# Selective state-space layer with gated residual, followed by a top-two expert layer

A Trainium2 kernel in raw Bass, and a series of changes to it. Each change is traced through the code, then its result is given.

The kernel handles the batch in two groups of 512 tokens, and each group passes a selective scan over 16 states, a gated residual, a router and nine experts of four column slots each. The tensor engine spreads the B and C rows and does the projections, transposes and expert products; the scalar engine makes decays, tanh gates and the high halves of float32r splits. The vector engine runs the scans, the routing and the expert sums, while GpSimd adds up most of the states and writes the low halves of the splits. Group 1's scan is interleaved with group 0's first expert slots, and buffers such as `hid`, `w_hi` and the PSUM banks alternate by parity. All order between engines comes from counting semaphores, several of them seeded at the start so that the first waits pass.

## The inputs

The reference program's inputs, by name, type and shape:

~~~text
x: float32 [4, 256, 256]
ctx_1024: float32 [4, 256, 128]
L0_xattn_in_proj_w: float32 [256, 128]
L0_xattn_conv_w: float32 [256, 4]
L0_xattn_conv_b: float32 [256]
L0_xattn_x_proj_w: float32 [40, 256]
L0_xattn_dt_proj_w: float32 [256, 8]
L0_xattn_dt_proj_b: float32 [256]
L0_xattn_A_log: float32 [256, 16]
L0_xattn_D: float32 [256]
L0_ffn_wg: float32 [8, 256]
L0_ffn_gate_w: float32 [8, 256, 512]
L0_ffn_up_w: float32 [8, 256, 512]
L0_ffn_down_w: float32 [8, 512, 256]
L0_ffn_shared_gate_w: float32 [256, 512]
L0_ffn_shared_up_w: float32 [256, 512]
L0_ffn_shared_down_w: float32 [512, 256]
~~~

## The kernel

This version passes the check below. Parts that the changes do not touch are left out, as marked.

~~~python
from contextlib import ExitStack
import concourse.bass as bass
from concourse import mybir
F32 = mybir.dt.float32
F32R = mybir.dt.float32r
BF16 = mybir.dt.bfloat16
I32 = mybir.dt.int32
ALU = mybir.AluOpType
ACT = mybir.ActivationFunctionType
AX_X = mybir.AxisListType.X
P = 128
B = 4
L = 256
TL = L // P
G = 2
GB = B // G
T = GB * L
TT = T // P
DM = 128
H = 256
KH = H // P
NS = 16
DR = 8
DC = 4
I = 512
E = 8
EPS = 1e-5
IC = I // P
X = E + 1
SLOTS = X * IC
UNITS = NS * KH
PAIR = 2 * IC
MATS = 3
MAT_COLS = KH * I
GATE, UP, DOWN = range(MATS)
SUMS_AHEAD = (2, 1)
BC = 2 * NS
PARTS = 3
XP = PARTS * BC + DR
SEED = 0x5F3759DF
CUTS = (2, 4, 6)
EARLY = NS // 4
PAIRS = E // 2
assert UNITS == (E // 2) * PAIR and (I // P) * H == MAT_COLS
C_INW = 0
C_TAPS = C_INW + H
C_IDENT = C_TAPS + DC * H
C_RANK = C_IDENT + P
C_SEL = C_RANK + E
C_CONVB = C_SEL + BC + 1
C_DTB = C_CONVB + KH
C_ALOG = C_DTB + KH
C_D = C_ALOG + KH * NS
C_XPW = C_D + KH
C_WG = C_XPW + KH * XP
C_END = C_WG + KH * E
def build(nc, x, ctx_t, params, dt_w, weights, out):
    with ExitStack() as stack:
        def sb(name, shape, dt=F32):
            return stack.enter_context(nc.sbuf_tensor(name, shape, dt))
        def ps(name, shape):
            return stack.enter_context(nc.psum_tensor(name, shape, F32))
        def sem(name):
            return stack.enter_context(nc.semaphore(name))
# ... lines 65 to 133 left out
        in_wk_done = sem("in_wk_done")
        w_in = [sem(f"w_in{m}") for m in range(MATS)]
        setup_pool, setup_exp, setup_dve = sem("setup_pool"), sem("setup_exp"), sem("setup_dve")
        conv_done = sem("conv_done")
        conv_taken = sem("conv_taken")
        u_done = sem("u_done")
        xdbl_done = sem("xdbl_done")
        dt_rows_done = sem("dt_rows_done")
        rows_hi_done = sem("rows_hi_done")
        rows_done = sem("rows_done")
        dtp_done = sem("dtp_done")
        abs_done = sem("abs_done")
        step_exp_done = sem("step_exp_done")
        step_w_done = sem("step_w_done")
        ln_done = sem("ln_done")
        step_rest_done = sem("step_rest_done")
        step_log_done = sem("step_log_done")
        delta_done = sem("delta_done")
        du_done = sem("du_done")
        z_done = sem("z_done")
        tanh_z_done = sem("tanh_z_done")
        gate2_done = sem("gate2_done")
        acc_ready = sem("acc_ready")
        yg_done = sem("yg_done")
        yt_done = sem("yt_done")
        x2_done = sem("x2_done")
        x2t_done = sem("x2t_done")
        x2_s_done = sem("x2_s_done")
        x2_hi_done = sem("x2_hi_done")
        x2_lo_done = sem("x2_lo_done")
        logits_done = sem("logits_done")
        shifted = sem("shifted")
        exp_done = sem("exp_done")
        out_stored = sem("out_stored")
        pre_link = sem("pre_link")
        post_link = sem("post_link")
        b_done = sem("b_done")
        c_done = sem("c_done")
        decay_done = sem("decay_done")
        drive_done = [sem(f"drive_done{k}") for k in range(KH)]
        b_taken = sem("b_taken")
# ... lines 175 to 188 left out
        def split_job(r, last):
            at = r % IC
            if at == IC - 1 and last < 1:
                return 2, GATE
            if at < 2 and last < 2:
                return 1, UP + at
            return None
        @block.sync
        def _(sp):
# ... lines 198 to 209 left out
            def load(n, e, m):
                sp.dma_start(w_raw[m][:, :], weights[e, m]).then_inc(w_in[m], 16)
            for m in range(MATS):
                load(0, 0, m)
            for first, end in ((1, X), (X, G * X)):
                with sp.Fori(first, end) as n:
                    for m in range(MATS):
                        sp.wait_ge(split_done, (n - 1) * MATS + m + 1)
                        load(n, n if first == 1 else n - X, m)
            for g in range(G):
# ... lines 220 to 224 left out
        def _(pe):
# ... lines 226 to 238 left out
            def x_proj(g):
                if g > 0:
                    pe.wait_ge(dt_rows_done, g)
                    pe.wait_ge(rows_done, g)
                for k in range(KH):
                    pe.wait_ge(u_done, g * KH + k + 1)
                    mm = nc.tensor.matmul(ps_up[0][0:XP, :], xp_w[:, k, :], u[g][:, k, :],
                                          start=(k == 0), stop=(k == KH - 1))
                mm.then_inc(xdbl_done, 1)
            def dt_proj(g):
                pe.wait_ge(dt_rows_done, g + 1)
                for k in range(KH):
                    if g > 0:
                        pe.wait_ge(abs_done, (g - 1) * KH + k + 1)
                    nc.tensor.matmul(ps_gate[k][:, :], dtw[:, k * P:(k + 1) * P], dt_rows[:, :],
                                     start=True, stop=True).then_inc(dtp_done, 1)
            def spread(g, n, bank, first, done):
                nc.tensor.matmul(bank[:, :], sel[:, bass.ds(n + first, 1)].to_broadcast([PARTS * BC, P]),
                                 rows[g][:, :], start=True, stop=True).then_inc(done, 1)
            def spread_b(g, n):
                pe.wait_ge(drive_done[1], g * NS + n + 1)
                if g == 0:
                    pe.wait_ge(b_taken, n + 1)
                else:
                    pe.wait_ge(drive_done[0], g * NS + n + 1)
                spread(g, n, ps_b, 0, b_done)
            def spread_c(g, n):
                pe.wait_ge(part_done, g * UNITS + n * KH + 2)
                spread(g, n, ps_c, NS, c_done)
            def sum_init():
                pe.wait_ge(acc_ready, 1)
                nc.tensor.matmul(ps_sum[:, :], ident, u[0][:, 0, :], start=True, stop=True, skip_group_check=True)
            def sum_unit(n, odd):
                pe.wait_ge(part_done, n * KH + 3)
                nc.tensor.matmul(ps_sum[:, :], ident, part_odd[:, :] if odd else part[0][:, :], start=False,
                                 stop=True, skip_group_check=True).then_inc(sum_done[0], 1)
            def states_of_0(first, end):
                with pe.Fori(0, (end - first) // 2) as m:
                    for odd in (1, 0):
                        n = m * 2 + (first + 1 - odd)
                        spread_c(0, n)
                        spread_b(0, n + 1)
                        sum_unit(n - 1, 1 - odd)
            def spreads(g, first, end):
                with pe.Fori(first, end) as n:
                    spread_b(g, n)
                    spread_c(g, n)
            def transpose_y(g):
                pe.wait_ge(yg_done, g + 1)
                for b in range(GB):
                    bank = ps_post[g][b][:, :].rearrange("p (t h) -> p t h", t=TL)
                    for t in range(TL):
                        for k in range(KH):
                            at = b * L + t * P
                            mm = nc.tensor.transpose(bank[:, t, k * P:(k + 1) * P], yg[:, k, at:at + P], ident)
                mm.then_inc(yt_done, 1)
            def transpose_x2(g):
                pe.wait_ge(x2_done, g + 1)
                for k in range(KH):
                    for t in range(TT):
                        mm = nc.tensor.transpose(ps_post[g][k][:, t * P:(t + 1) * P], x2[:, t, k * P:(k + 1) * P], ident)
                mm.then_inc(x2t_done, 1)
            def logits(g):
                pe.wait_ge(x2_s_done, g + 1)
                for t in range(TT):
                    for k in range(KH):
                        mm = nc.tensor.matmul(ps_logits[g][:, t * E:(t + 1) * E], x2_s[:, k, t * P:(t + 1) * P],
                                              wg[:, k, :], start=(t == 0 and k == 0), stop=(k == KH - 1),
                                              skip_group_check=True)
                mm.then_inc(logits_done, 1)
            def gate_up(g, p, r):
                c, at, i = g * SLOTS + p * PAIR + r, r % IC, (r // IC + g) % 2
                if at == 0:
                    pe.wait_ge(split_done, expert(g, p, r) * MATS + UP + 1)
                pe.wait_ge(hid_done, c + 1)
                for bank, m in ((ps_gate[r % 2], GATE), (ps_up[r % 2], UP)):
                    todo = [(w, act, k) for w, act in ((w_hi, x2_hi), (w_hi, x2_lo), (w_lo, x2_hi)) for k in range(KH)]
                    for n, (w, act, k) in enumerate(todo):
                        col = k * I + at * P
                        mm = nc.tensor.matmul(bank[:, :], w[i][m][:, col:col + P], act[g][:, k, :],
                                              start=(n == 0), stop=(n == len(todo) - 1))
                mm.then_inc(gu_done, 1)
            def down(g, p, r):
                c, at, i = g * SLOTS + p * PAIR + r, r % IC, (r // IC + g) % 2
                if at == 0:
                    pe.wait_ge(split_done, expert(g, p, r) * MATS + DOWN + 1)
                    pe.wait_ge(y_taken, expert(g, p, r) + 1)
                pe.wait_ge(hid_lo_done, c + 3)
                for t in range(TT):
                    for n, (h, w) in enumerate(((hid_hi, w_hi), (hid_hi, w_lo), (hid_lo, w_hi))):
                        mm = nc.tensor.matmul(ps_y[t // 2][:, t % 2, :], h[r % 2][:, t * P:(t + 1) * P],
                                              w[i][DOWN][:, at * H:(at + 1) * H],
                                              start=(at == 0 and n == 0 and t % 2 == 0),
                                              stop=(at == IC - 1 and n == 2), skip_group_check=True)
                mm.then_inc(down_done, 1)
            def expert(g, p, r):
                return g * X + p * 2 + r // IC
            def pair(g, p, states):
                for r in range(PAIR):
                    ahead = states and r % KH == 1
                    n = EARLY + p * (PAIR // KH) + (r + 1) // KH
                    if ahead:
                        spread_b(1, n)
                    gate_up(g, p, r + 2)
                    if ahead:
                        spread_c(1, n)
                    down(g, p, r)
            pe.wait_ge(setup_pool, 1)
# ... lines 347 to 354 left out
            pe.wait_ge(setup_pool, 4)
            spreads(0, 0, 1)
            convolve(1, [1])
            spread_b(0, 1)
            sum_init()
            states_of_0(1, CUTS[0] + 1)
            x_proj(1)
            states_of_0(CUTS[0] + 1, CUTS[1] + 1)
            dt_proj(1)
            states_of_0(CUTS[1] + 1, NS - 1)
            spread_c(0, NS - 1)
            pe.wait_ge(rows_done, G)
            pe.wait_ge(b_taken, NS + 1)
            spread_b(1, 0)
            sum_unit(NS - 2, 0)
            sum_unit(NS - 1, 1)
            spread_c(1, 0)
            pe.wait_ge(abs_done, G * KH)
            spreads(1, 1, 2)
            transpose_y(0)
            spreads(1, 2, EARLY - 1)
            transpose_x2(0)
            spread_b(1, EARLY - 1)
            logits(0)
            spread_c(1, EARLY - 1)
            pe.wait_ge(x2_lo_done, 1)
            gate_up(0, 0, 0)
            spreads(1, EARLY, EARLY + 1)
            gate_up(0, 0, 1)
            for g in range(G):
                pair(g, 0, states=g == 0)
                with pe.Fori(1, PAIRS - 1) as p:
                    pair(g, p, states=g == 0)
                for r in range(PAIR):
                    gate_up(g, PAIRS - 1, r + 2)
                    down(g, PAIRS - 1, r)
                    if g == 0 and r == 0:
                        transpose_y(1)
                    if g == 0 and r == 5:
                        transpose_x2(1)
                    if g == 0 and r == 7:
                        logits(1)
                for r in range(IC):
                    if r < 2:
                        gate_up(g, PAIRS, r + 2)
                    elif g + 1 < G:
                        if r == 2:
                            pe.wait_ge(x2_lo_done, g + 2)
                        gate_up(g + 1, 0, r - 2)
                    down(g, PAIRS, r)
        @block.scalar
        def _(act):
            def take_conv(g):
                for k in range(KH):
                    act.wait_ge(conv_done, g * KH + k + 1)
                    if g > 0:
                        act.wait_ge(delta_done, (g - 1) * KH + k + 1)
                    bank = ps_y[k][:, :, :].rearrange("p t h -> p (t h)")
                    nc.scalar.activation(conv_h[:, k, :], bank, ACT.Identity, bias=convb[:, k:k + 1], scale=0.5)
                    nc.scalar.activation(tanh_u[:, k, :], bank, ACT.Tanh, bias=convb[:, k:k + 1],
                                         scale=0.5).then_inc(conv_taken, 1)
            def take_z(g):
                act.wait_ge(z_done, g + 1)
                nc.scalar.activation(tanh_z[:, :, :], z[:, :, :], ACT.Tanh, scale=0.5).then_inc(tanh_z_done, 1)
            def take_rows(g):
                act.wait_ge(xdbl_done, g + 1)
                nc.scalar.copy(dt_rows[:, :], ps_up[0][PARTS * BC:XP, :]).then_inc(dt_rows_done, 1)
                nc.scalar.copy(rows[g][:, :], ps_up[0][0:PARTS * BC, :]).then_inc(rows_hi_done, 1)
# ... lines 423 to 435 left out
            def unit_decay(g, n, k):
                v = g * UNITS + n * KH + k
                act.wait_ge(scan_done, v + 1)
                dst = decay[k][:, :, 1:L]
                nc.scalar.activation(dst, delta[g][:, k, :].rearrange("p (b l) -> p b l", b=GB)[:, :, 1:L], ACT.Exp,
                                     scale=a_neg[:, k, bass.ds(n, 1)]).then_inc(decay_done, 1)
            def take_b(n):
                act.wait_ge(b_done, n + 1)
                act.wait_ge(drive_done[0], n + 1)
                nc.scalar.copy(b_row[:, :], ps_b[:, :]).then_inc(b_taken, 1)
            def decays(g, first, end):
                act.wait_ge(delta_done, (g + 1) * KH)
                with act.Fori(first, end) as n:
                    if g == 0:
                        take_b(n)
                    for k in range(KH):
                        unit_decay(g, n, k)
            def take_x2(g):
                act.wait_ge(x2t_done, g + 1)
                for k in range(KH):
                    ins = nc.scalar.copy(x2_s[:, k, :], ps_post[g][k][:, :])
                ins.then_inc(x2_s_done, 1)
                act.wait_ge(x2_s_done, g + 1)
                nc.scalar.copy(x2_hi[g][:, :, :], x2_s[:, :, :]).then_inc(x2_hi_done, 1)
            def router_exp(g):
                act.wait_ge(shifted, g + 1)
                nc.scalar.activation(prob[:, :, :], logit[:, :, :], ACT.Exp).then_inc(exp_done, 1)
            def split_hi(n, i, m):
                act.wait_ge(w_in[m], (n + 1) * 16)
                if not (isinstance(n, int) and n < 2):
                    if m == DOWN:
                        act.wait_ge(down_done, (n - 1) * IC + 2)
                    else:
                        act.wait_ge(gu_done, (n - 1) * IC)
                nc.scalar.copy(w_hi[i][m][:, :], w_raw[m][:, :]).then_inc(w_hi_done, 1)
            def gate_tanh(g, q, r):
                act.wait_ge(gu_done, g * SLOTS + q + 1)
                nc.scalar.activation(tanh_g[r % 2][:, :], ps_gate[r % 2][:, :], ACT.Tanh, scale=0.5).then_inc(tanh_done, 1)
            def round_hid(g, q, r):
                c = g * SLOTS + q
                act.wait_ge(hid_done, c + 3)
                act.wait_ge(down_done, c + 1)
                nc.scalar.copy(hid_hi[r % 2][:, :], hid[r % 2][:, :]).then_inc(hid_hi_done, 1)
            def slot(g, p, r, last=0, units=False):
                gate_tanh(g, p * PAIR + r, r)
                if units:
                    unit_decay(1, EARLY + p * (PAIR // KH) + r // KH, r % KH)
                round_hid(g, p * PAIR + r, r)
                if split_job(r, last):
                    ahead, m = split_job(r, last)
                    split_hi(g * X + p * 2 + r // IC + ahead, (r // IC + ahead + g) % 2, m)
# ... lines 487 to 528 left out
        def _(pool):
            nc.gpsimd.memset(ctx_sb[:, :, 0:DC - 1], 0.0).then_inc(setup_pool, 1)
            for i in range(2):
                nc.gpsimd.memset(decay[i][:, :, 0:1], 0.0).then_inc(setup_pool, 1)
            pool.wait_ge(par_in, 32)
            nc.gpsimd.tensor_copy(sel[:, :], par[0:PARTS * BC, C_SEL:C_CONVB]).then_inc(setup_pool, 1)
            for k in range(KH):
                pool.sem_inc(sum_done[k], SUMS_AHEAD[k])
                pool.sem_inc(drive_done[k], 1)
            pool.sem_inc(hid_lo_done, 2)
            def start_sum(g):
                pool.wait_ge(xdbl_done, g + 1)
                pool.wait_ge(du_done, (g + 1) * KH)
                nc.gpsimd.tensor_tensor(u[g][:, :, :], u[g][:, :, :], d_skip.unsqueeze(2).to_broadcast([P, KH, T]),
                                        ALU.mult).then_inc(acc_ready, 1)
                pool.wait_ge(acc_ready, g + 1)
            def first_drive(n):
                pool.wait_ge(b_taken, n + 2)
                pool.wait_ge(scan_done, n * KH + 1)
                nc.gpsimd.tensor_tensor(drive[0][:, :], du[0][:, 0, :], b_row[:, :], ALU.mult).then_inc(drive_done[0], 1)
            def add_unit(g, n, k):
                pool.wait_ge(part_done, g * UNITS + n * KH + k + 3)
                pool.wait_ge(sum_done[k], g * NS + n + SUMS_AHEAD[k])
                nc.gpsimd.tensor_tensor(u[g][:, k, :], u[g][:, k, :], part[k][:, :], ALU.add).then_inc(sum_done[k], 1)
            def states_of_0(first, end):
                with pool.Fori(first, end) as n:
                    first_drive(n + 1)
                    add_unit(0, n, 1)
            def sums(g, first, end):
                with pool.Fori(first, end) as n:
                    for k in range(KH):
                        add_unit(g, n, k)
            def split_lo(n, i, m):
                pool.wait_ge(w_hi_done, n * MATS + m + 1)
                nc.gpsimd.tensor_tensor(w_lo[i][m][:, :], w_raw[m][:, :], w_hi[i][m][:, :].bitcast(F32),
                                        ALU.subtract).then_inc(split_done, 1)
            def rest_hid(g, q, r):
                pool.wait_ge(hid_hi_done, g * SLOTS + q + 1)
                nc.gpsimd.tensor_tensor(hid_lo[r % 2][:, :], hid[r % 2][:, :], hid_hi[r % 2][:, :].bitcast(F32),
                                        ALU.subtract).then_inc(hid_lo_done, 1)
            def rest_x2(g):
                pool.wait_ge(x2_hi_done, g + 1)
                nc.gpsimd.tensor_tensor(x2_lo[g][:, :, :], x2_s[:, :, :], x2_hi[g][:, :, :].bitcast(F32),
                                        ALU.subtract).then_inc(x2_lo_done, 1)
            def slot(g, p, r, last=0, units=False):
                rest_hid(g, p * PAIR + r, r)
                if split_job(r, last):
                    ahead, m = split_job(r, last)
                    split_lo(g * X + p * 2 + r // IC + ahead, (r // IC + ahead + g) % 2, m)
                if units:
                    add_unit(1, EARLY + p * (PAIR // KH) + r // KH, r % KH)
            for m in range(MATS):
                split_lo(0, 0, m)
            start_sum(0)
            first_drive(0)
            states_of_0(0, CUTS[1])
            split_lo(1, 1, GATE)
            states_of_0(CUTS[1], NS - 1)
            start_sum(1)
            add_unit(0, NS - 1, 1)
            sums(1, 0, 2)
            rest_x2(0)
            sums(1, 2, EARLY)
            for g in range(G):
                for r in range(PAIR):
                    slot(g, 0, r, units=g == 0)
                with pool.Fori(1, PAIRS - 1) as p:
                    for r in range(PAIR):
                        slot(g, p, r, units=g == 0)
                for r in range(PAIR):
                    slot(g, PAIRS - 1, r, last=g * (r // IC))
                    if g == 0 and r == 6:
                        rest_x2(1)
                for r in range(IC):
                    slot(g, PAIRS, r, last=2 * g)
        @block.vector
        def _(dve):
            links = {}
            def link(ins, chain):
                links[chain.name] = links.get(chain.name, 0) + 1
                ins.then_inc(chain, 1)
                dve.wait_ge(chain, links[chain.name])
            def pre(ins):
                link(ins, pre_link)
            def post(ins):
                link(ins, post_link)
            def rsqrt(step):
                y = yi[:, :].bitcast(F32)
                step(nc.vector.tensor_scalar(ve[:, :], mv[:, :, 1], EPS, None, ALU.add))
                step(nc.vector.tensor_scalar(yi[:, :], ve[:, :].bitcast(I32), 1, None, ALU.logical_shift_right))
                step(nc.vector.tensor_scalar(yi[:, :], yi[:, :], -1.0, float(SEED), ALU.mult, ALU.add))
                for _ in range(3):
                    step(nc.vector.scalar_tensor_tensor(out=nr[:, :], in0=y, scalar=-0.5, in1=y, op0=ALU.mult,
                                                        op1=ALU.mult))
                    step(nc.vector.tensor_tensor(nr[:, :], nr[:, :], ve[:, :], ALU.mult))
                    step(nc.vector.scalar_tensor_tensor(out=y, in0=nr[:, :], scalar=1.5, in1=y, op0=ALU.add,
                                                        op1=ALU.mult))
            def moments(g, step):
                for t in range(TT):
                    ins = nc.vector.bn_stats(stats[:, t, :], x_sb[:, g * GB + t // TL, t % TL, :])
                step(ins)
                for t in range(TT):
                    ins = nc.vector.bn_aggr(mv[:, t, :], stats[:, t, :])
                step(ins)
            def normed(g, dst):
                for t in range(TT):
                    ins = nc.vector.tensor_scalar(dst(t), x_sb[:, g * GB + t // TL, t % TL, :], mv[:, t, 0:1],
                                                  yi[:, t:t + 1].bitcast(F32), ALU.subtract, ALU.mult)
                return ins
            def pre_norm(g):
                if g > 0:
                    dve.wait_ge(gate2_done, g)
                normed(g, lambda t: z[:, t % TL, (t // TL) * L:(t // TL + 1) * L]).then_inc(z_done, 1)
            def pre_u(g):
                for k in range(KH):
                    dve.wait_ge(conv_taken, g * KH + k + 1)
                    nc.vector.scalar_tensor_tensor(out=u[g][:, k, :], in0=tanh_u[:, k, :], scalar=1.0,
                                                   in1=conv_h[:, k, :], op0=ALU.add, op1=ALU.mult).then_inc(u_done, 1)
            def pre_gate(g):
                dve.wait_ge(tanh_z_done, g + 1)
                nc.vector.scalar_tensor_tensor(out=gate2[g][:, :, :], in0=tanh_z[:, :, :], scalar=1.0,
                                               in1=z[:, :, :], op0=ALU.add, op1=ALU.mult).then_inc(gate2_done, 1)
            def pre_rows(g):
                a, b, c = (slice(n * BC, (n + 1) * BC) for n in range(PARTS))
                dve.wait_ge(rows_hi_done, g + 1)
                nc.vector.tensor_tensor(row_rest[c, :], ps_up[0][c, :], rows[g][c, :], ALU.subtract)
                pre(nc.vector.tensor_tensor(rows[g][b, :], ps_up[0][b, :], rows[g][b, :], ALU.subtract))
                pre(nc.vector.tensor_copy(row_mid[c, :], row_rest[c, :]))
                nc.vector.tensor_tensor(rows[g][c, :], row_rest[c, :], row_mid[c, :],
                                        ALU.subtract).then_inc(rows_done, 1)
            def pre_step(g):
                halves = [(k, g * KH + k + 1) for k in range(KH)]
                for k, count in halves:
                    dve.wait_ge(step_exp_done, count)
                    nc.vector.tensor_scalar(step_w[:, k, :], step_e[:, k, :], 1.0, None, ALU.add).then_inc(step_w_done, 1)
                for k, count in halves:
                    dve.wait_ge(step_w_done, count)
# ... lines 666 to 673 left out
                for k, count in halves:
                    dve.wait_ge(step_log_done, count)
                    nc.vector.scalar_tensor_tensor(out=delta[g][:, k, :], in0=step_v[:, k, :], scalar=0.0,
                                                   in1=step_e[:, k, :], op0=ALU.max, op1=ALU.add).then_inc(delta_done, 1)
                for k, count in halves:
                    dve.wait_ge(delta_done, count)
                    nc.vector.tensor_tensor(du[g][:, k, :], delta[g][:, k, :], u[g][:, k, :],
                                            ALU.mult).then_inc(du_done, 1)
            def unit_drive(g, n, k):
                if g == 0:
                    dve.wait_ge(b_taken, n + 2)
                else:
                    dve.wait_ge(b_done, NS + n + 1)
                dve.wait_ge(scan_done, g * UNITS + n * KH + k + 1)
                nc.vector.tensor_tensor(drive[k][:, :], du[g][:, k, :], ps_b[:, :], ALU.mult).then_inc(drive_done[k], 1)
            def unit_scan(g, n, k):
                v = g * UNITS + n * KH + k
                dve.wait_ge(drive_done[k], g * NS + n + 2)
                dve.wait_ge(decay_done, v + 1)
                dve.wait_ge(part_done, v + 1)
                nc.vector.tensor_tensor_scan(state[k][:, :], decay[k][:, :, :].rearrange("p b l -> p (b l)"),
                                             drive[k][:, :], 0.0, ALU.mult, ALU.add).then_inc(scan_done, 1)
            def unit_part(g, n, k, odd=0):
                dve.wait_ge(c_done, g * NS + n + 1)
                dve.wait_ge(scan_done, g * UNITS + n * KH + k + 3)
                dve.wait_ge(sum_done[k], g * NS + n + (1 if g == 0 else SUMS_AHEAD[k]))
                dst = part_odd if odd and k == 0 else part[k]
                nc.vector.tensor_tensor(dst[:, :], state[k][:, :], ps_c[:, :], ALU.mult).then_inc(part_done, 1)
            def units_of_0(first, end):
                dve.wait_ge(du_done, KH)
                with dve.Fori(0, (end - first) // 2) as m:
                    for odd in range(2):
                        n = m * 2 + (first + odd)
                        unit_drive(0, n, 1)
                        for k in range(KH):
                            unit_scan(0, n, k)
                        for k in range(KH):
                            unit_part(0, n, k, odd)
            def units_of_1(first, end):
                dve.wait_ge(du_done, G * KH)
                with dve.Fori(first, end) as n:
                    for step in (unit_drive, unit_scan, unit_part):
                        for k in range(KH):
                            step(1, n, k)
            def post_gate(g):
                for k in range(KH):
                    dve.wait_ge(sum_done[k], (g + 1) * NS + SUMS_AHEAD[k])
                    y = ps_sum[:, :] if (g, k) == (0, 0) else u[g][:, k, :]
                    ins = nc.vector.scalar_tensor_tensor(out=yg[:, k, :], in0=y, scalar=0.5, in1=gate2[g][:, k, :],
                                                         op0=ALU.mult, op1=ALU.mult)
                ins.then_inc(yg_done, 1)
            def post_add(g):
                dve.wait_ge(yt_done, g + 1)
                for b in range(GB):
                    xb = x_sb[:, g * GB + b].rearrange("p t h -> p (t h)")
                    ins = nc.vector.tensor_tensor(xb, xb, ps_post[g][b][:, :], ALU.add)
                post(ins)
            def post_norm(g):
                normed(g, lambda t: x2[:, t, :]).then_inc(x2_done, 1)
            def wide(ap):
                return ap.unsqueeze(2).to_broadcast([P, TT, E])
            ranks = rank.unsqueeze(1).to_broadcast([P, TT, E])
            top, total, first, second, mark, share = (small[:, n, :] for n in range(6))
            def route_exp(g):
                dve.wait_ge(logits_done, g + 1)
                lg = ps_logits[g][:, 0:TT * E].rearrange("p (t e) -> p t e", t=TT)
                post(nc.vector.tensor_reduce(top, lg, AX_X, ALU.max))
                nc.vector.tensor_tensor(logit[:, :, :], lg, wide(top), ALU.subtract).then_inc(shifted, 1)
            def route_first(g):
                dve.wait_ge(exp_done, g + 1)
                post(nc.vector.tensor_reduce(total, prob[:, :, :], AX_X, ALU.add))
                post(nc.vector.reciprocal(total, total))
                post(nc.vector.tensor_tensor(prob[:, :, :], prob[:, :, :], wide(total), ALU.mult))
                post(nc.vector.tensor_reduce(first, prob[:, :, :], AX_X, ALU.max))
                post(nc.vector.tensor_tensor(pick[:, :, :], prob[:, :, :], wide(first), ALU.is_equal))
                post(nc.vector.tensor_tensor(pick[:, :, :], pick[:, :, :], ranks, ALU.mult))
                post(nc.vector.tensor_reduce(mark, pick[:, :, :], AX_X, ALU.max))
                post(nc.vector.tensor_tensor(pick[:, :, :], ranks, wide(mark), ALU.is_equal))
            def route_second(g):
                post(nc.vector.scalar_tensor_tensor(out=rest[:, :, :], in0=pick[:, :, :], scalar=-2.0,
                                                    in1=prob[:, :, :], op0=ALU.mult, op1=ALU.add))
                post(nc.vector.tensor_reduce(second, rest[:, :, :], AX_X, ALU.max))
                post(nc.vector.tensor_tensor(pick2[:, :, :], rest[:, :, :], wide(second), ALU.is_equal))
                post(nc.vector.tensor_tensor(pick2[:, :, :], pick2[:, :, :], ranks, ALU.mult))
                post(nc.vector.tensor_reduce(mark, pick2[:, :, :], AX_X, ALU.max))
                post(nc.vector.tensor_tensor(pick2[:, :, :], ranks, wide(mark), ALU.is_equal))
            def route_weights(g):
                post(nc.vector.tensor_tensor(share, first, second, ALU.add))
                post(nc.vector.tensor_scalar(share, share, 2.0, None, ALU.mult))
                post(nc.vector.reciprocal(share, share))
                post(nc.vector.tensor_tensor(pick[:, :, :], pick[:, :, :], pick2[:, :, :], ALU.add))
                post(nc.vector.tensor_tensor(pick[:, :, :], pick[:, :, :], prob[:, :, :], ALU.mult))
                post(nc.vector.tensor_tensor(wts[g][:, :, :], pick[:, :, :], wide(share), ALU.mult))
            def gate_mul(g, q, r):
                dve.wait_ge(tanh_done, g * SLOTS + q + 1)
                dve.wait_ge(hid_done, g * SLOTS + q + 2)
                nc.vector.scalar_tensor_tensor(out=gated[:, :], in0=tanh_g[r % 2][:, :], scalar=1.0,
                                               in1=ps_gate[r % 2][:, :], op0=ALU.add, op1=ALU.mult).then_inc(gated_done, 1)
            def up_mul(g, q, r):
                dve.wait_ge(gated_done, g * SLOTS + q + 1)
                dve.wait_ge(hid_lo_done, g * SLOTS + q + 1)
                nc.vector.tensor_tensor(hid[r % 2][:, :], gated[:, :], ps_up[r % 2][:, :], ALU.mult).then_inc(hid_done, 1)
            def add_expert(g, e):
                dve.wait_ge(down_done, g * SLOTS + e * IC + IC + 2)
                for t in range(TT):
                    weight = 0.5 if isinstance(e, int) and e == E else wts[g][:, t, bass.ds(e, 1)]
                    xt = x_sb[:, g * GB + t // TL, t % TL, :]
                    ins = nc.vector.scalar_tensor_tensor(out=xt, in0=ps_y[t // 2][:, t % 2, :], scalar=weight,
                                                         in1=xt, op0=ALU.mult, op1=ALU.add)
                ins.then_inc(y_taken, 1)
            def slot(g, p, r, units=False):
                unit = (1, EARLY + p * (PAIR // KH) + r // KH, r % KH)
                gate_mul(g, p * PAIR + r, r)
                if units:
                    unit_drive(*unit)
                up_mul(g, p * PAIR + r, r)
                if r % IC == 1:
                    if isinstance(p, int) and p == 0 and r == 1:
                        if g > 0:
                            add_expert(g - 1, E)
                    else:
                        add_expert(g, p * 2 + r // IC - 1)
                if units:
                    unit_scan(*unit)
                    unit_part(*unit)
            dve.wait_ge(conv_w_in, 16)
            for k in range(KH):
                half = slice(k * P, (k + 1) * P)
                nc.vector.tensor_tensor(in_wk[:, :, half], taps[:, :, half],
                                        in_w[:, half].unsqueeze(1).to_broadcast([P, DC, P]),
                                        ALU.mult).then_inc(in_wk_done, 1)
            dve.wait_ge(par_in, 32)
            nc.vector.tensor_scalar(convb[:, :], par[:, C_CONVB:C_DTB], 0.5, None, ALU.mult).then_inc(setup_dve, 1)
            dve.wait_ge(setup_exp, 1)
            nc.vector.tensor_scalar(a_neg[:, :, :], a_neg[:, :, :], -1.0, None, ALU.mult).then_inc(setup_dve, 1)
            for s, n in ((hid_done, 2), (down_done, 2), (scan_done, 2), (part_done, 2), (y_taken, 1)):
                dve.sem_inc(s, n)
# ... lines 811 to 819 left out
            pre_rows(0)
            pre_gate(0)
            pre_step(0)
            pre_norm(1)
            units_of_0(0, CUTS[0])
            pre_u(1)
            units_of_0(CUTS[0], CUTS[1])
            pre_rows(1)
            units_of_0(CUTS[1], CUTS[2])
            pre_step(1)
            units_of_0(CUTS[2], NS)
            units_of_1(0, 1)
            post_gate(0)
            units_of_1(1, 2)
            post_add(0)
            moments(0, post)
            rsqrt(post)
            post_norm(0)
            units_of_1(2, EARLY)
            pre_gate(1)
            route_exp(0)
            route_first(0)
            route_second(0)
            route_weights(0)
            for g in range(G):
                for r in range(PAIR):
                    slot(g, 0, r, units=g == 0)
                    if g == 1 and r == 0:
                        route_weights(1)
                with dve.Fori(1, PAIRS - 1) as p:
                    for r in range(PAIR):
                        slot(g, p, r, units=g == 0)
                for r in range(PAIR):
                    slot(g, PAIRS - 1, r)
                    if g == 0 and r == 0:
                        post_gate(1)
                    if g == 0 and r == 1:
                        post_add(1)
                    if g == 0 and r == 2:
                        moments(1, post)
                    if g == 0 and r == 3:
                        rsqrt(post)
                    if g == 0 and r == 4:
                        post_norm(1)
                for r in range(IC):
                    slot(g, PAIRS, r)
                    if g == 0 and r == 0:
                        route_exp(1)
                    if g == 0 and r == 2:
                        route_first(1)
                    if g == 0 and r == 3:
                        route_second(1)
            add_expert(G - 1, E)
def kernel(x, ctx_1024, L0_xattn_in_proj_w, L0_xattn_conv_w, L0_xattn_conv_b, L0_xattn_x_proj_w,
# ... lines 874 to 878 left out
    def halves(a):
        a = np.asarray(a).reshape(-1, P, int(np.prod(np.shape(a)[1:], dtype=int)))
        return a.transpose(1, 0, 2).reshape(P, -1)
    xp = np.asarray(L0_xattn_x_proj_w).T
    xp = np.concatenate([xp[:, DR:]] * PARTS + [xp[:, :DR]], axis=1)
    sel = np.zeros((P, BC + 1), np.float32)
    sel[:PARTS * BC, :BC] = np.tile(np.eye(BC, dtype=np.float32), (PARTS, 1))
    params = np.concatenate([
        np.asarray(L0_xattn_in_proj_w).T, np.tile(np.asarray(L0_xattn_conv_w).T.reshape(1, -1), (P, 1)),
        np.eye(P, dtype=np.float32),
        np.tile(np.arange(E, 0, -1, dtype=np.float32), (P, 1)), sel,
# ... lines 890 to 903 left out
    args = [nc.dram_tensor(name, a.shape, mybir.dt.from_np(a.dtype), kind="ExternalInput").ap()
            for name, a in arrays.items()]
    args.append(nc.dram_tensor("out", (B, L, H), F32, kind="ExternalOutput").ap())
# ... lines 907 to 910 left out
~~~

## The check

Each version is built for the chip and then run in the instruction-level simulator with its race detector on. The run must end, and the outputs must be finite and agree with the reference within bounds. A version can fail by a data race (a PSUM bank conflict among them), a semaphore race, a deadlock, NaN or inf, wrong values, a read of memory that it has not written, or a refusal by the build. The simulator fills memory that was never written with NaN and refuses most reads of bytes that still belong to an earlier tile.

## Change 1, to the kernel above

~~~diff
--- before.py
+++ after.py
@@ -399,7 +399,7 @@
                         gate_up(g, PAIRS, r + 2)
                     elif g + 1 < G:
                         if r == 2:
-                            pe.wait_ge(x2_lo_done, g + 2)
+                            pe.wait_ge(x2_hi_done, g + 2)
                         gate_up(g + 1, 0, r - 2)
                     down(g, PAIRS, r)
         @block.scalar
~~~

Before `gate_up(1, 0, 0)`, in the last loop of the first group, the tensor engine now waits on `x2_hi_done` instead of `x2_lo_done`, with the same count. Two things are to be checked: whether `rest_x2(1)` has finished writing `x2_lo[1]` before `gate_up(1, 0, 0)` reads it, and whether `x2_hi_done` at `g + 2` stands for a complete `x2_hi[1]`.

On GpSimd, `rest_x2(1)` stands after `slot` 30 of group 0 (`if g == 0 and r == 6:`) and ahead of slot 31. On the tensor engine, `down(0, PAIRS, 1)` comes just before the changed wait. There `c` is 33, and `pe.wait_ge(hid_lo_done, c + 3)` asks for 36. `pool.sem_inc(hid_lo_done, 2)` seeds the count and each `rest_hid` adds one, so 36 means that slots 0 to 33 are done.

The Trainium skill, "GPSIMD Engine Reference", says that each Q7 core starts an instruction once it has finished its share of the one before, and that an instruction completes when all eight cores are done. The completion of `rest_hid` for slot 33 therefore covers `rest_x2(1)`, and `gate_up(1, 0, 0)` reads a finished `x2_lo[1]`.

`x2_hi_done` rises only in `take_x2`, once per group, on the single copy that writes all of `x2_hi[g][:, :, :]`. The wait runs with `g` at 0 and asks for 2, so the copy for group 1 has completed.

Verdict: it passes the check.

Result: the version passed the check.

## Change 2, on top of change 1

~~~diff
--- before.py
+++ after.py
@@ -153,6 +153,7 @@
         z_done = sem("z_done")
         tanh_z_done = sem("tanh_z_done")
         gate2_done = sem("gate2_done")
+        gated_z_done = sem("gated_z_done")
         acc_ready = sem("acc_ready")
         yg_done = sem("yg_done")
         yt_done = sem("yt_done")
@@ -312,9 +313,11 @@
                     pe.wait_ge(split_done, expert(g, p, r) * MATS + UP + 1)
                 pe.wait_ge(hid_done, c + 1)
                 for bank, m in ((ps_gate[r % 2], GATE), (ps_up[r % 2], UP)):
-                    todo = [(w, act, k) for w, act in ((w_hi, x2_hi), (w_hi, x2_lo), (w_lo, x2_hi)) for k in range(KH)]
+                    todo = [(w, act, k) for w, act in ((w_hi, x2_hi), (w_lo, x2_hi), (w_hi, x2_lo)) for k in range(KH)]
                     for n, (w, act, k) in enumerate(todo):
                         col = k * I + at * P
+                        if isinstance(p, int) and (p, r, m, n) == (0, 0, GATE, 2 * KH):
+                            pe.wait_ge(x2_lo_done, g + 1)
                         mm = nc.tensor.matmul(bank[:, :], w[i][m][:, col:col + P], act[g][:, k, :],
                                               start=(n == 0), stop=(n == len(todo) - 1))
                 mm.then_inc(gu_done, 1)
@@ -374,10 +377,9 @@
             transpose_y(0)
             spreads(1, 2, EARLY - 1)
             transpose_x2(0)
-            spread_b(1, EARLY - 1)
+            spreads(1, EARLY - 1, EARLY)
             logits(0)
-            spread_c(1, EARLY - 1)
-            pe.wait_ge(x2_lo_done, 1)
+            pe.wait_ge(x2_hi_done, 1)
             gate_up(0, 0, 0)
             spreads(1, EARLY, EARLY + 1)
             gate_up(0, 0, 1)
@@ -566,6 +568,11 @@
                 pool.wait_ge(hid_hi_done, g * SLOTS + q + 1)
                 nc.gpsimd.tensor_tensor(hid_lo[r % 2][:, :], hid[r % 2][:, :], hid_hi[r % 2][:, :].bitcast(F32),
                                         ALU.subtract).then_inc(hid_lo_done, 1)
+            def pre_gate_1():
+                pool.wait_ge(tanh_z_done, 2)
+                nc.gpsimd.tensor_tensor(tanh_z[:, :, :], tanh_z[:, :, :], z[:, :, :], ALU.mult).then_inc(gated_z_done, 1)
+                pool.wait_ge(gated_z_done, 1)
+                nc.gpsimd.tensor_tensor(gate2[1][:, :, :], tanh_z[:, :, :], z[:, :, :], ALU.add).then_inc(gate2_done, 1)
             def rest_x2(g):
                 pool.wait_ge(x2_hi_done, g + 1)
                 nc.gpsimd.tensor_tensor(x2_lo[g][:, :, :], x2_s[:, :, :], x2_hi[g][:, :, :].bitcast(F32),
@@ -577,18 +584,21 @@
                     split_lo(g * X + p * 2 + r // IC + ahead, (r // IC + ahead + g) % 2, m)
                 if units:
                     add_unit(1, EARLY + p * (PAIR // KH) + r // KH, r % KH)
-            for m in range(MATS):
-                split_lo(0, 0, m)
+            split_lo(0, 0, GATE)
+            split_lo(0, 0, UP)
+            first_drive(0)
             start_sum(0)
-            first_drive(0)
-            states_of_0(0, CUTS[1])
+            states_of_0(0, CUTS[2])
+            split_lo(0, 0, DOWN)
             split_lo(1, 1, GATE)
-            states_of_0(CUTS[1], NS - 1)
+            states_of_0(CUTS[2], NS - 1)
             start_sum(1)
             add_unit(0, NS - 1, 1)
             sums(1, 0, 2)
+            pre_gate_1()
+            sums(1, 2, 3)
             rest_x2(0)
-            sums(1, 2, EARLY)
+            sums(1, 3, EARLY)
             for g in range(G):
                 for r in range(PAIR):
                     slot(g, 0, r, units=g == 0)
@@ -716,6 +726,7 @@
                         for k in range(KH):
                             step(1, n, k)
             def post_gate(g):
+                dve.wait_ge(gate2_done, g + 1)
                 for k in range(KH):
                     dve.wait_ge(sum_done[k], (g + 1) * NS + SUMS_AHEAD[k])
                     y = ps_sum[:, :] if (g, k) == (0, 0) else u[g][:, k, :]
@@ -836,16 +847,16 @@
             rsqrt(post)
             post_norm(0)
             units_of_1(2, EARLY)
-            pre_gate(1)
             route_exp(0)
-            route_first(0)
-            route_second(0)
-            route_weights(0)
             for g in range(G):
                 for r in range(PAIR):
                     slot(g, 0, r, units=g == 0)
-                    if g == 1 and r == 0:
-                        route_weights(1)
+                    if g == 0 and r == 0:
+                        route_first(0)
+                    if g == 0 and r == 1:
+                        route_second(0)
+                    if r == 2:
+                        route_weights(g)
                 with dve.Fori(1, PAIRS - 1) as p:
                     for r in range(PAIR):
                         slot(g, p, r, units=g == 0)
~~~

The change moves group 1's gate to GpSimd, reorders GpSimd's early work, puts the `x2_lo` products last behind a wait inside `gate_up`, and spreads the routing over the first slots. Two things are to be checked: whether every read of `x2_lo[0]` follows `rest_x2(0)`, and whether `du[0][:, 0, :]` is complete when `first_drive(0)` reads it ahead of `start_sum(0)`.

`gate_up` now lists six products per bank, and those with `x2_lo` are `n` 4 and 5. `pe.wait_ge(x2_lo_done, g + 1)` stands ahead of `n == 2 * KH` in the `GATE` bank of `gate_up(0, 0, 0)`, the first call of all. Every read of `x2_lo[0]` lies behind the increment of `rest_x2(0)`, so this place holds.

`du[0][:, 0, :]` is written in `pre_step(0)` by the multiply that follows `dve.wait_ge(delta_done, count)` and raises `du_done`. `first_drive(0)` now stands ahead of `start_sum(0)`, and so ahead of `pool.wait_ge(du_done, (g + 1) * KH)`. Its own wait on `scan_done` asks for 1, and the seed is 2.

Its wait on `b_taken` is met by `take_b(0)`, which `decays` runs after `act.wait_ge(delta_done, (g + 1) * KH)`. That covers both writes of `delta[0]` and no write of `du[0]`. `take_b(0)` also waits on `b_done`, from the spread of `rows[0]`, and on `drive_done[0]`, seeded with 1. Nothing in this chain waits on `du_done`, so GpSimd reads `du[0]` unordered against the vector engine's write.

Verdict: it fails with a data race.

Result: the version failed with a data race.

~~~text
RaceCondition: Single-core race (core 0)
READ(du0) without proper synchronization with prior op WRITE(du0) which is DVE instruction #64, but this READ is only synchronized with DVE instructions through #63.
Prior Instruction I-3649 : DVE TensorTensor wait:S[delta_done]>=1 out=[dt.float32@du0_set:[[1024, 128], [1, 512]]] in=[dt.float32@delta0_set:[[1024, 128], [1, 512]], dt.float32@u0_set:[[1024, 128], [1, 512]]] op=AluOpType.mult  update:S[du_done]++1
Current Instruction I-3023 :  PL TensorTensor wait:S[scan_done]>=1 out=[dt.float32@drive0_set:[[512, 128], [1, 512]]] in=[dt.float32@du0_set:[[1024, 128], [1, 512]], dt.float32@b_row_set:[[512, 128], [1, 512]]] op=AluOpType.mult  update:S[drive_done0]++1
~~~

## Change 3, to the kernel above

~~~diff
--- before.py
+++ after.py
@@ -374,10 +374,9 @@
             transpose_y(0)
             spreads(1, 2, EARLY - 1)
             transpose_x2(0)
-            spread_b(1, EARLY - 1)
+            spreads(1, EARLY - 1, EARLY)
             logits(0)
-            spread_c(1, EARLY - 1)
-            pe.wait_ge(x2_lo_done, 1)
+            pe.wait_ge(x2_hi_done, 1)
             gate_up(0, 0, 0)
             spreads(1, EARLY, EARLY + 1)
             gate_up(0, 0, 1)
~~~

The tensor engine issues `spread_c(1, EARLY - 1)` before `logits(0)`, and before `gate_up(0, 0, 0)` it waits on `x2_hi_done` instead of `x2_lo_done`. Two things are to be checked: whether the `part_done` count that `spread_c(1, EARLY - 1)` awaits can be reached without `logits(0)`, and whether `x2_lo[0]` is fully written by `rest_x2(0)` before `gate_up(0, 0, 0)` reads it.

`spread_c(1, EARLY - 1)` waits for `part_done` at 32 + 6 + 2 = 40. The seed is 2 and group 0 gives 32, so six parts of group 1 are needed, those of states 0 to 2. On the vector engine they stand in `units_of_1(0, 1)`, `units_of_1(1, 2)` and the first trip of `units_of_1(2, EARLY)`, all ahead of `route_exp(0)`, which holds the wait on `logits_done`. The count needs nothing from `logits(0)`, so this place holds.

`gate_up(0, 0, 0)` first reads `x2_lo[0]` in its third product. `rest_x2(0)` writes that buffer after `pool.wait_ge(x2_hi_done, g + 1)`, a count of 1. The tensor engine's `pe.wait_ge(x2_hi_done, 1)` is released by the same increment.

The other waits reach less far. `split_done` at 2 and `hid_done` at 1 concern earlier work. `part_done` at 40 reaches GpSimd through `sum_done[0]` at 20, which is 2 + 16 + 2, so only through `sums(1, 0, 2)`, placed ahead of `rest_x2(0)`. The matmuls can read `x2_lo[0]` while GpSimd is still writing it.

Verdict: it fails with a data race.

Result: the version failed with a data race.

~~~text
RaceCondition: Single-core race (core 0)
READ(x2_lo0) without proper synchronization with prior op WRITE(x2_lo0) which is Pool instruction #52, but this READ is only synchronized with Pool instructions through #51.
Prior Instruction I-3111 :  PL TensorTensor wait:S[x2_hi_done]>=1 out=[dt.float32r@x2_lo0_set:[[1024, 128], [1, 1024]]] in=[dt.float32@step_ln_set:[[1024, 128], [1, 1024]], dt.float32@x2_hi0_set:[[1024, 128], [1, 1024]]] op=AluOpType.subtract  update:S[x2_lo_done]++1
Current Instruction I-409 :  PE Matmult out=[dt.float32@ps_gate0_set:[[512, 128], [1, 512]]] in=[dt.float32r@x2_lo0_set:[[1024, 128], [1, 512]], dt.float32r@w_hi00_set:[[1024, 128], [1, 128]]] start_tensor_calc=False stop_tensor_calc=False tile_size=(128, 128) tile_position=(0, 0) 
~~~

## Change 4, on top of change 1

~~~diff
--- before.py
+++ after.py
@@ -153,6 +153,7 @@
         z_done = sem("z_done")
         tanh_z_done = sem("tanh_z_done")
         gate2_done = sem("gate2_done")
+        gated_z_done = sem("gated_z_done")
         acc_ready = sem("acc_ready")
         yg_done = sem("yg_done")
         yt_done = sem("yt_done")
@@ -312,9 +313,11 @@
                     pe.wait_ge(split_done, expert(g, p, r) * MATS + UP + 1)
                 pe.wait_ge(hid_done, c + 1)
                 for bank, m in ((ps_gate[r % 2], GATE), (ps_up[r % 2], UP)):
-                    todo = [(w, act, k) for w, act in ((w_hi, x2_hi), (w_hi, x2_lo), (w_lo, x2_hi)) for k in range(KH)]
+                    todo = [(w, act, k) for w, act in ((w_hi, x2_hi), (w_lo, x2_hi), (w_hi, x2_lo)) for k in range(KH)]
                     for n, (w, act, k) in enumerate(todo):
                         col = k * I + at * P
+                        if isinstance(p, int) and (p, r, m, n) == (0, 0, GATE, 2 * KH):
+                            pe.wait_ge(x2_lo_done, g + 1)
                         mm = nc.tensor.matmul(bank[:, :], w[i][m][:, col:col + P], act[g][:, k, :],
                                               start=(n == 0), stop=(n == len(todo) - 1))
                 mm.then_inc(gu_done, 1)
@@ -566,6 +569,11 @@
                 pool.wait_ge(hid_hi_done, g * SLOTS + q + 1)
                 nc.gpsimd.tensor_tensor(hid_lo[r % 2][:, :], hid[r % 2][:, :], hid_hi[r % 2][:, :].bitcast(F32),
                                         ALU.subtract).then_inc(hid_lo_done, 1)
+            def pre_gate_1():
+                pool.wait_ge(tanh_z_done, 2)
+                nc.gpsimd.tensor_tensor(tanh_z[:, :, :], tanh_z[:, :, :], z[:, :, :], ALU.mult).then_inc(gated_z_done, 1)
+                pool.wait_ge(gated_z_done, 1)
+                nc.gpsimd.tensor_tensor(gate2[1][:, :, :], tanh_z[:, :, :], z[:, :, :], ALU.add).then_inc(gate2_done, 1)
             def rest_x2(g):
                 pool.wait_ge(x2_hi_done, g + 1)
                 nc.gpsimd.tensor_tensor(x2_lo[g][:, :, :], x2_s[:, :, :], x2_hi[g][:, :, :].bitcast(F32),
@@ -577,18 +585,22 @@
                     split_lo(g * X + p * 2 + r // IC + ahead, (r // IC + ahead + g) % 2, m)
                 if units:
                     add_unit(1, EARLY + p * (PAIR // KH) + r // KH, r % KH)
-            for m in range(MATS):
-                split_lo(0, 0, m)
+            split_lo(0, 0, GATE)
+            split_lo(0, 0, UP)
+            pool.wait_ge(du_done, KH)
+            first_drive(0)
             start_sum(0)
-            first_drive(0)
-            states_of_0(0, CUTS[1])
+            states_of_0(0, CUTS[2])
+            split_lo(0, 0, DOWN)
             split_lo(1, 1, GATE)
-            states_of_0(CUTS[1], NS - 1)
+            states_of_0(CUTS[2], NS - 1)
             start_sum(1)
             add_unit(0, NS - 1, 1)
             sums(1, 0, 2)
+            pre_gate_1()
+            sums(1, 2, 3)
             rest_x2(0)
-            sums(1, 2, EARLY)
+            sums(1, 3, EARLY)
             for g in range(G):
                 for r in range(PAIR):
                     slot(g, 0, r, units=g == 0)
@@ -716,6 +728,7 @@
                         for k in range(KH):
                             step(1, n, k)
             def post_gate(g):
+                dve.wait_ge(gate2_done, g + 1)
                 for k in range(KH):
                     dve.wait_ge(sum_done[k], (g + 1) * NS + SUMS_AHEAD[k])
                     y = ps_sum[:, :] if (g, k) == (0, 0) else u[g][:, k, :]
@@ -836,16 +849,16 @@
             rsqrt(post)
             post_norm(0)
             units_of_1(2, EARLY)
-            pre_gate(1)
             route_exp(0)
-            route_first(0)
-            route_second(0)
-            route_weights(0)
             for g in range(G):
                 for r in range(PAIR):
                     slot(g, 0, r, units=g == 0)
-                    if g == 1 and r == 0:
-                        route_weights(1)
+                    if g == 0 and r == 0:
+                        route_first(0)
+                    if g == 0 and r == 1:
+                        route_second(0)
+                    if r == 2:
+                        route_weights(g)
                 with dve.Fori(1, PAIRS - 1) as p:
                     for r in range(PAIR):
                         slot(g, p, r, units=g == 0)
~~~

Group 1's gate moves to GpSimd, whose early work is reordered with a `du_done` wait before `first_drive(0)`; `gate_up` takes the `x2_lo` products last, and routing spreads over the first slots. Two things are to be checked: whether `du[0]` is complete when `first_drive(0)` reads it, and whether `post_gate(1)` reads `gate2[1]` only after both instructions of `pre_gate_1` have finished.

`du[0]` is written by the two multiplies at the end of `pre_step(0)`, one per half, each raising `du_done` by one. `pre_step(1)` writes `du[1]` and comes later on the vector engine. `pool.wait_ge(du_done, KH)` asks for 2 and stands directly ahead of `first_drive(0)`, so both halves are complete when GpSimd reads `du[0][:, 0, :]`.

`gate2_done` rises once in `pre_gate(0)` and once on the second instruction of `pre_gate_1`; the call `pre_gate(1)` is gone. `pre_norm(1)` waits for `gate2_done` at 1 before it rewrites `z`, and `tanh_z_done` reaches 2 only from that new `z`. `pre_gate_1` therefore follows `pre_gate(0)`, and a count of 2 includes its increment.

Its second instruction stands behind `pool.wait_ge(gated_z_done, 1)`, raised by its first, so a count of 2 covers both. `dve.wait_ge(gate2_done, g + 1)` asks for 2 in `post_gate(1)`, ahead of the read. The value is `tanh_z * z + z`, equal to the `(tanh_z + 1) * z` of `pre_gate`.

Verdict: it passes the check.

Result: the version passed the check.

## Change 5, on top of change 4

~~~diff
--- before.py
+++ after.py
@@ -377,10 +377,9 @@
             transpose_y(0)
             spreads(1, 2, EARLY - 1)
             transpose_x2(0)
-            spread_b(1, EARLY - 1)
+            spreads(1, EARLY - 1, EARLY)
             logits(0)
-            spread_c(1, EARLY - 1)
-            pe.wait_ge(x2_lo_done, 1)
+            pe.wait_ge(x2_hi_done, 1)
             gate_up(0, 0, 0)
             spreads(1, EARLY, EARLY + 1)
             gate_up(0, 0, 1)
@@ -849,16 +848,16 @@
             rsqrt(post)
             post_norm(0)
             units_of_1(2, EARLY)
+            pre_gate(1)
             route_exp(0)
+            route_first(0)
+            route_second(0)
+            route_weights(0)
             for g in range(G):
                 for r in range(PAIR):
                     slot(g, 0, r, units=g == 0)
-                    if g == 0 and r == 0:
-                        route_first(0)
-                    if g == 0 and r == 1:
-                        route_second(0)
-                    if r == 2:
-                        route_weights(g)
+                    if g == 1 and r == 0:
+                        route_weights(1)
                 with dve.Fori(1, PAIRS - 1) as p:
                     for r in range(PAIR):
                         slot(g, p, r, units=g == 0)
~~~

The change puts `pre_gate(1)` and the unspread routing calls back on the vector engine, moves `spread_c(1, EARLY - 1)` before `logits(0)`, and waits on `x2_hi_done` before `gate_up(0, 0, 0)`. Two things are to be checked: whether the wait inside `gate_up` precedes every read of `x2_lo[0]`, and whether all accesses to `tanh_z` and `gate2[1]` by `pre_gate(1)` and `pre_gate_1` are ordered.

In `gate_up(0, 0, 0)` the products `n` 4 and 5 take `x2_lo`, and `pe.wait_ge(x2_lo_done, g + 1)` stands ahead of `n == 2 * KH` in the `GATE` bank. All later reads of `x2_lo[0]` lie behind it in the tensor engine's program, so this place holds.

`pre_gate_1` stays on GpSimd: it overwrites `tanh_z` with `tanh_z * z`, then writes `gate2[1]`. Behind it stands `sums(1, 2, 3)`. On the vector engine, `pre_gate(1)` follows `units_of_1(2, EARLY)`, whose `unit_part(1, 3, 0)` waits for `sum_done[0]` at 16 + 3 + 2 = 21. The seed is 2 and group 0 gives 16, so the add of state 2 in `sums(1, 2, 3)` must be complete. By the Trainium skill, "GPSIMD Engine Reference", each core takes instructions in turn, so both writes of `pre_gate_1` are complete too.

The accesses are ordered, but in the wrong sense. `pre_gate(1)` reads the overwritten `tanh_z` and replaces `gate2[1]` by `(tanh_z * z + 1) * z` instead of `(tanh_z + 1) * z`. `post_gate(1)` multiplies by it, and group 1's outputs are wrong.

Verdict: it gives wrong values.

Result: the version gave wrong values.

~~~text
output 0 (4, 256, 256): relative error 3.236e-01 (under 2e-2 is asked for); farthest at (2, 135, 69): -19.26007080078125 for -0.15437626838684082
~~~

## Change 6, on top of change 4

~~~diff
--- before.py
+++ after.py
@@ -377,10 +377,9 @@
             transpose_y(0)
             spreads(1, 2, EARLY - 1)
             transpose_x2(0)
-            spread_b(1, EARLY - 1)
+            spreads(1, EARLY - 1, EARLY)
             logits(0)
-            spread_c(1, EARLY - 1)
-            pe.wait_ge(x2_lo_done, 1)
+            pe.wait_ge(x2_hi_done, 1)
             gate_up(0, 0, 0)
             spreads(1, EARLY, EARLY + 1)
             gate_up(0, 0, 1)
@@ -585,15 +584,13 @@
                     split_lo(g * X + p * 2 + r // IC + ahead, (r // IC + ahead + g) % 2, m)
                 if units:
                     add_unit(1, EARLY + p * (PAIR // KH) + r // KH, r % KH)
-            split_lo(0, 0, GATE)
-            split_lo(0, 0, UP)
-            pool.wait_ge(du_done, KH)
+            for m in range(MATS):
+                split_lo(0, 0, m)
+            start_sum(0)
             first_drive(0)
-            start_sum(0)
-            states_of_0(0, CUTS[2])
-            split_lo(0, 0, DOWN)
+            states_of_0(0, CUTS[1])
             split_lo(1, 1, GATE)
-            states_of_0(CUTS[2], NS - 1)
+            states_of_0(CUTS[1], NS - 1)
             start_sum(1)
             add_unit(0, NS - 1, 1)
             sums(1, 0, 2)
~~~

The change returns GpSimd's early work to the order with `start_sum(0)` before `first_drive(0)`, moves `spread_c(1, EARLY - 1)` before `logits(0)`, and waits on `x2_hi_done` before `gate_up(0, 0, 0)`. Two things are to be checked: whether the wait inside `gate_up` precedes every read of `x2_lo[0]`, and whether `first_drive(0)` reads `du[0]` only after its last write.

In `gate_up(0, 0, 0)` the first four products of the `GATE` bank read `x2_hi[0]`, `w_hi` and `w_lo`, covered by `x2_hi_done` at 1 and `split_done` at 2. Products 4 and 5 read `x2_lo[0]`, and `pe.wait_ge(x2_lo_done, g + 1)` stands ahead of `n == 2 * KH`. The Trainium skill, "TensorE: Matmul & The Clock Gate", says that matmuls start in program order. The `UP` bank and all later calls therefore read `x2_lo[0]` after `rest_x2(0)` too.

`start_sum(0)` again stands ahead of `first_drive(0)` and contains `pool.wait_ge(du_done, (g + 1) * KH)`, which asks for 2. `pre_step(0)` raises `du_done` once per half, on the two writes of `du[0]`, and `pre_step(1)` writes `du[1]`. `first_drive(0)` lies behind that wait on GpSimd and reads a complete `du[0]`.

The moved `spread_c(1, EARLY - 1)` waits for `part_done` at 40, which is the seed 2, 32 parts of group 0 and six of group 1. Those six precede `route_exp(0)` on the vector engine, so they need nothing from `logits(0)`.

Verdict: it passes the check.

Result: the version passed the check.

## Change 7, on top of change 4

~~~diff
--- before.py
+++ after.py
@@ -377,10 +377,9 @@
             transpose_y(0)
             spreads(1, 2, EARLY - 1)
             transpose_x2(0)
-            spread_b(1, EARLY - 1)
+            spreads(1, EARLY - 1, EARLY)
             logits(0)
-            spread_c(1, EARLY - 1)
-            pe.wait_ge(x2_lo_done, 1)
+            pe.wait_ge(x2_hi_done, 1)
             gate_up(0, 0, 0)
             spreads(1, EARLY, EARLY + 1)
             gate_up(0, 0, 1)
@@ -597,10 +596,8 @@
             start_sum(1)
             add_unit(0, NS - 1, 1)
             sums(1, 0, 2)
-            pre_gate_1()
-            sums(1, 2, 3)
             rest_x2(0)
-            sums(1, 3, EARLY)
+            sums(1, 2, EARLY)
             for g in range(G):
                 for r in range(PAIR):
                     slot(g, 0, r, units=g == 0)
~~~

The change drops the call of `pre_gate_1`, joins the two `sums` calls around `rest_x2(0)`, moves `spread_c(1, EARLY - 1)` before `logits(0)`, and waits on `x2_hi_done` before `gate_up(0, 0, 0)`. Two things are to be checked: whether `gate2[1]` is written and `gate2_done` reaches 2 for `post_gate(1)`, and whether the wait inside `gate_up` precedes every read of `x2_lo[0]`.

`gate2_done` rises in `pre_gate` and in `pre_gate_1`. In the version it starts from, the vector engine calls `pre_gate(0)` but no `pre_gate(1)`, and GpSimd's `pre_gate_1()` gave the second increment. With that call dropped, the count stays at 1. `post_gate(1)` begins with `dve.wait_ge(gate2_done, g + 1)` and asks for 2.

The vector engine stops there, after slot 24 of group 0. `hid_done` is 2 + 25 = 27, and `y_taken` is 1 + 5 = 6, since `add_expert(0, 5)` belongs to slot 25. The tensor engine's `down(0, 3, 0)` waits for `y_taken` at 7. The scalar engine's `round_hid` for slot 25 waits for `hid_done` at 28. GpSimd's `rest_hid` for slot 25 waits for `hid_hi_done` at 26 and has 25. None of them raises `gate2_done`, so nothing moves.

The wait ahead of `n == 2 * KH` in `gate_up(0, 0, 0)` precedes every `x2_lo[0]` product, so that place holds. `gate2[1]` also has no writer, a second fault, but `post_gate(1)` waits before it would read it.

Verdict: it deadlocks.

Result: the version deadlocked.

~~~text
DeadlockException: Deadlock detected!
simulate(): machine quiescent with 17 timeline(s) still parked — deadlock:
  core 0 I-1033: parked on SemWait { wait: SyncWait { sync_type: semaphore, id: 165, ant_name: Some("y_taken"), wait_mode: sem_ge_imm, wait_value: Some(7), wait_reg: None }, receive_overhead_ns: 12 }
  core 0 I-2674: parked on SemWait { wait: SyncWait { sync_type: semaphore, id: 159, ant_name: Some("hid_done"), wait_mode: sem_ge_imm, wait_value: Some(28), wait_reg: None }, receive_overhead_ns: 4 }
  core 0 I-3342: parked on SemWait { wait: SyncWait { sync_type: semaphore, id: 160, ant_name: Some("hid_hi_done"), wait_mode: sem_ge_imm, wait_value: Some(26), wait_reg: None }, receive_overhead_ns: 35 }
[cut]
~~~
